# A change to a kernel

A Trainium2 kernel in raw Bass for eight cores. Each change is traced through the code before it is run; then its result is given, and at the end why.

## The inputs

From the reference program:

~~~python
kernel_name = 'mk_seq_postln_d1_jaxref_4096_8fc910'
def setup_inputs(seed: int = 0):
    np.random.seed(seed)
    _w = jnp.asarray
    def _L0_attn_setup():
        import jax, jax.numpy as jnp
        import numpy as np
        import math
        D_MODEL = 2048
        D_STATE = 16
        EXPAND = 2
        D_INNER = D_MODEL * EXPAND
        DT_RANK = math.ceil(D_MODEL / 16)
        BATCH, SEQ_LEN = (2, 512)
        key = jax.random.key(seed)
        ks = jax.random.split(key, 6)
        x = jax.random.normal(ks[0], (BATCH, SEQ_LEN, D_INNER), dtype=jnp.float32)
        A_log = jnp.log(jax.random.uniform(ks[1], (D_INNER, D_STATE), minval=0.5, maxval=16.0, dtype=jnp.float32))
        D = jnp.ones((D_INNER,), dtype=jnp.float32)
        x_proj_w = 0.02 * jax.random.normal(ks[2], (DT_RANK + 2 * D_STATE, D_INNER), dtype=jnp.float32)
        dt_init_std = DT_RANK ** (-0.5)
        dt_proj_w = jax.random.uniform(ks[3], (D_INNER, DT_RANK), minval=-dt_init_std, maxval=dt_init_std, dtype=jnp.float32)
        dt = jnp.exp(jax.random.uniform(ks[4], (D_INNER,), dtype=jnp.float32) * (math.log(0.1) - math.log(0.001)) + math.log(0.001))
        dt = jnp.clip(dt, 0.0001, None)
        dt_proj_b = dt + jnp.log(-jnp.expm1(-dt))
        return {'x': x, 'A_log': A_log, 'D': D, 'x_proj_w': x_proj_w, 'dt_proj_w': dt_proj_w, 'dt_proj_b': dt_proj_b}
    _L0_attn_in = _L0_attn_setup()
    def _L0_ffn_setup():
        import jax, jax.numpy as jnp
        import numpy as np
        QMAX = 127.0
        key = jax.random.key(seed)
        k1, k2 = jax.random.split(key)
        input_act = jax.random.normal(k1, (4, 2048, 4096), dtype=jnp.float32)
        weight = jax.random.normal(k2, (4096, 4096), dtype=jnp.float32) * 0.02
        return {'input_act': input_act, 'weight': weight}
    _L0_ffn_in = _L0_ffn_setup()
    _d = {
        "L0_attn_x": _L0_attn_in["x"],
        "L0_attn_A_log": _L0_attn_in["A_log"],
        "L0_attn_D": _L0_attn_in["D"],
        "L0_attn_x_proj_w": _L0_attn_in["x_proj_w"],
        "L0_attn_dt_proj_w": _L0_attn_in["dt_proj_w"],
        "L0_attn_dt_proj_b": _L0_attn_in["dt_proj_b"],
        "L0_ffn_weight": _L0_ffn_in["weight"],
    }
    _x0 = _d["L0_attn_x"]
    _d["L0_attn_x"] = jax.random.normal(jax.random.fold_in(jax.random.key(seed), 1), (4, 2048, 4096), dtype=_x0.dtype)
    del _x0
    return _d
~~~

## The kernel

This version passes the check below. Parts that the changes do not touch are left out, as marked.

~~~python
from contextlib import ExitStack
import numpy as np
import concourse.bass as bass
import concourse.mybir as mybir
from concourse.bass_utils import run_bass_kernel_spmd
F32 = mybir.dt.float32
BF16 = mybir.dt.bfloat16
F16 = mybir.dt.float16
AF = mybir.ActivationFunctionType
OP = mybir.AluOpType
AX = mybir.AxisListType
MAGIC = 1536.0
EPS = 1e-5
def _build(D, P, L, N, R):
    assert D == 4096 and P == 1024 and L == 1024 and N == 16 and R == 128
    T = P + L
    NT = D // 128
    G = NT * N
    NC8 = L // 128
    XP = R + 2 * N
    NB = D // 128
    NJ = D // 512
    nc = bass.Bass("TRN2", target_bir_lowering=False)
    def dram_in(name, shape, dt=F32):
        return nc.dram_tensor(name, shape, dt, kind="ExternalInput").ap()
    xT = dram_in("xT", [D, T])
    x_own = dram_in("x_own", [L, D])
    alog_in = dram_in("alog", [128, NT * N])
    dvec_in = dram_in("dvec", [128, NT])
    dtb_in = dram_in("dtb", [128, NT])
    xpw_in = dram_in("xpw", [128, NT * XP])
    dtw_in = dram_in("dtw", [R, D])
    W_in = dram_in("W", [D, D])
    identb_in = dram_in("identb", [128, 128], BF16)
    identh_in = dram_in("identh", [128, 128], F16)
    identf_in = dram_in("identf", [128, 128])
    out_hbm = nc.dram_tensor("out", [L, D], F32, kind="ExternalOutput").ap()
    c_hbm = nc.dram_tensor("c_st", [4, L], BF16).ap()
    yT_hbm = nc.dram_tensor("yT_st", [L, D], BF16).ap()
    r_hbm = nc.dram_tensor("r_st", [L, D], F32).ap()
    es = ExitStack()
    with es:
        def sem(name):
            return es.enter_context(nc.semaphore(name))
        l_small, l_xw, l_dw = sem("l_small"), sem("l_xw"), sem("l_dw")
        l_x = [sem(f"l_x{k}") for k in range(4)]
        l_w = [sem(f"l_w{k}") for k in range(5)]
        l_h = [sem(f"l_h{k}") for k in range(6)]
        l_u, l_up = sem("l_u"), sem("l_up")
        l_cst, l_C = sem("l_cst"), sem("l_C")
        l_xp, l_xo = sem("l_xp"), sem("l_xo")
        l_yst = [sem(f"l_yst{k}") for k in range(2)]
        l_xe = [sem(f"l_xe{k}") for k in range(2)]
        l_ye = sem("l_ye")
        l_W = [sem(f"l_W{k}") for k in range(2)]
        l_dch = [sem(f"l_dch{k}") for k in range(4)]
        l_rst = [sem(f"l_rst{k}") for k in range(4)]
        l_rl = [sem(f"l_rl{k}") for k in range(3)]
        l_out = [sem(f"l_out{k}") for k in range(3)]
        p_xproj, p_bt = sem("p_xproj"), sem("p_bt")
        p_dtp, p_c, p_P, p_O, p_y = sem("p_dtp"), sem("p_c"), sem("p_P"), sem("p_O"), sem("p_y")
        p_T, p_F, p_w = sem("p_T"), sem("p_F"), sem("p_w")
        v_xw, v_xc, v_A, v_bc, v_dtin = sem("v_xw"), sem("v_xc"), sem("v_A"), sem("v_bc"), sem("v_dtin")
        v_BT, v_dg, v_dD = sem("v_BT"), sem("v_dg"), sem("v_dD")
        v_R, v_c, v_P, v_O, v_w = sem("v_R"), sem("v_c"), sem("v_P"), sem("v_O"), sem("v_w")
        v_z, v_nm, v_am, v_qs = sem("v_z"), sem("v_nm"), sem("v_am"), sem("v_qs")
        v_wam, v_wqs, v_ev = sem("v_wam"), sem("v_wqs"), sem("v_ev")
        v_tiny = sem("v_tiny")
        v_asc, v_fo, v_r = sem("v_asc"), sem("v_fo"), sem("v_r")
        v_var, v_n = sem("v_var"), sem("v_n")
        a_A, a_xc, a_dtin = sem("a_A"), sem("a_xc"), sem("a_dtin")
        a_exp, a_ln = sem("a_exp"), sem("a_ln")
        a_E, a_dA, a_y = sem("a_E"), sem("a_dA"), sem("a_y")
        a_ssq, a_rs, a_q = sem("a_ssq"), sem("a_rs"), sem("a_q")
        a_wr = sem("a_wr")
        a_wq, a_ev, a_sq, a_fr = sem("a_wq"), sem("a_ev"), sem("a_sq"), sem("a_fr")
        g_dw, g_up, g_uo, g_x, g_w = sem("g_dw"), sem("g_up"), sem("g_uo"), sem("g_x"), sem("g_w")
        g_c = sem("g_c")
        g_d, g_eps, g_xm, g_dd = sem("g_d"), sem("g_eps"), sem("g_xm"), sem("g_dd")
        def sb(stack, name, cols, dt=F32, parts=128):
            return stack.enter_context(nc.sbuf_tensor(name, [parts, cols], dt))
        def pst(stack, name, cols, dt=F32):
            return stack.enter_context(nc.psum_tensor(name, [128, cols], dt))
        identb = sb(es, "identb_sb", 128, BF16)
        identh = sb(es, "identh_sb", 128, F16)
        identf = sb(es, "identf_sb", 128)
# ... lines 87 to 100 left out
        rssq = sb(es, "rssq", NC8 * NJ)
        fst = sb(es, "fst", NC8 * 8)
        esAD = ExitStack()
        dtin = sb(esAD, "dtin", T, BF16)
        dtw16 = sb(esAD, "dtw16", D, BF16)
        A_sb = sb(esAD, "A_sb", G)
        dtb = sb(esAD, "dtb_sb", NT)
        dvec = sb(esAD, "dvec_sb", NT)
        esX = ExitStack()
        alog = sb(esX, "alog_sb", G)
        xwf = sb(esX, "xwf", NT * XP)
        xw16 = sb(esX, "xw16", NT * XP, BF16)
        dwf = sb(esX, "dwf", D)
        xld = [sb(esX, f"xld{k}", T) for k in range(4)]
        xb = [sb(esX, f"xb{k}", T, BF16) for k in range(4)]
        ps_dtin = pst(esX, "ps_dtin", T)
        ps_bc = pst(esX, "ps_bc", T)
        esX.close()
        esD = ExitStack()
        BT = sb(esD, "BT", 2 * NC8 * 32, BF16)
        ones = sb(esD, "ones", 16, BF16)
        tot = [sb(esD, f"tot{k}", 1) for k in range(2)]
        carry = sb(esD, "carry", 2 * N)
        carryZ = sb(esD, "carryZ", 2 * 4)
        dD = [sb(esD, f"dD{k}", 128, BF16) for k in range(2)]
        xp = sb(esD, "xp", P)
        ebuf = sb(esD, "ebuf", 1024)
        dtp = [sb(esD, f"dtp{k}", P) for k in range(2)]
        up = [sb(esD, f"up{k}", P, BF16) for k in range(2)]
        upT = [sb(esD, f"upT{k}", P, BF16) for k in range(2)]
        Er = [sb(esD, f"Er{k}", P, BF16) for k in range(3)]
        Ez = [sb(esD, f"Ez{k}", P, BF16) for k in range(2)]
        wr = [sb(esD, f"wr{k}", P, BF16) for k in range(4)]
        wT = [sb(esD, f"wT{k}", P, BF16) for k in range(5)]
        diagB = sb(esD, "diagB", N * NC8 * 128, BF16)
        diagC = sb(esD, "diagC", N * NC8 * 128, BF16)
        xo = sb(esD, "xo", L)
        dto = [sb(esD, f"dto{k}", L) for k in range(3)]
        uo = sb(esD, "uo", L, BF16)
        Crep = sb(esD, "Crep", 4 * L, BF16)
        gz = [sb(esD, f"gz{k}", L, BF16) for k in range(2)]
        uT = [sb(esD, f"uT{k}", L, BF16) for k in range(2)]
        x16 = [sb(esD, f"x16{k}", L, BF16) for k in range(2)]
        dAr = [sb(esD, f"dAr{k}", L, BF16) for k in range(4)]
        hr = [sb(esD, f"hr{k}", L, BF16) for k in range(5)]
        hT = [sb(esD, f"hT{k}", L, BF16) for k in range(6)]
        yTs = sb(esD, "yTs", 2 * L, BF16)
        yT16 = [yTs[:, k * L : (k + 1) * L] for k in range(2)]
        bcS = yTs[0:32, :]
        ps_I = [pst(esD, f"ps_I{k}", L) for k in range(2)]
        ps_y = pst(esD, "ps_y", L)
        ps_dt = pst(esD, "ps_dt", 512)
        ps_c = pst(esD, "ps_c", 512)
        esD.close()
        esAD.close()
        esF = ExitStack()
        qb2 = sb(esF, "qb2", 2 * D, F16)
        qb = [qb2[:, k * D : (k + 1) * D] for k in range(2)]
# ... lines 159 to 175 left out
        LQ = len(units)
        units += [(NJ - 2, tt) for tt in range(4)] + [(NJ - 1, tt) for tt in range(4)]
        units += [(jg, tt) for tt in range(4, NC8) for jg in (NJ - 2, NJ - 1)]
        NQ = len(units)
        SQ = LQ + 4
        last_q = [units.index((NJ - 1, tt)) for tt in range(NC8)]
        stats_at = {last_q[tt] + 1: tt for tt in range(NC8)}
        norm_at = {last_q[tt] + 2: tt for tt in range(NC8)}
        PL = N + 7
        PZ = PL - 3
        ZN = (2, 6, 10, 14)
        def is_z(k):
            return k % N in ZN
        def nz(k):
            return 4 * (k // N) + sum(1 for z in ZN if z < k % N)
        def nx(k):
            return k - nz(k)
        turned, n_h = [0] * 6, []
        for k in range(G):
            turned[k % 6] += not is_z(k)
            n_h.append(turned[k % 6])
        items, slot_items = [("P", p) for p in range(PZ) if is_z(p)], {}
        for k in range(G):
            here = ([("P", k + PZ)] if k + PZ < G and is_z(k + PZ) else []) + [("O", k)]
            slot_items[k] = here
            items += here
        place = {it: k for k, it in enumerate(items)}
        mm_at, exp_at, ln_at = {}, {}, {}
        for i in range(2, NT):
            for c in range(4):
                mm_at[(i - 2) * N + 2 * c - 3] = (i, c)
                exp_at[(i - 2) * N + 2 * c - 2] = (i, c)
            for half in range(2):
                ln_at[(i - 2) * N + 4 * half + 1] = (i, half)
        diag_order = [("P", z) for z in ZN]
        for k in range(N):
            diag_order += [("B", k)] if k in ZN else [("B", k), ("C", k)]
        diag_at = {it: k for k, it in enumerate(diag_order)}
        y_at, c_at = {}, {}
        for p in range(PL - 4, G):
            if not is_z(p):
                c_at.setdefault(p - PL + 4 + (p % N == 0), []).append(p)
        for k in range(G):
            y_at.setdefault(k - k % N + max(k % N + 3, 5 + (k % N) // 2), []).append(k)
        def sE(tt):
            return (2, 4)[tt] if tt < 2 else tt + 4
        def sW(b):
            return (0, 1, 3, 5)[b] if b < 4 else b + 8
        def kE(tt, grp):
            return 4 * sE(tt) + grp
        def kW(b, grp):
            return 4 * sW(b) + grp
        blk = es.enter_context(nc.Block())
        @blk.sync
        def _(sp):
            sp.dma_start(out=xwf[:], in_=xpw_in[:]).then_inc(l_xw, 16)
            sp.dma_start(out=alog[:], in_=alog_in[:]).then_inc(l_small, 16)
            sp.dma_start(out=dtb[:], in_=dtb_in[:]).then_inc(l_small, 16)
            sp.dma_start(out=dvec[:], in_=dvec_in[:]).then_inc(l_small, 16)
            sp.dma_start(out=identb[:], in_=identb_in[:]).then_inc(l_small, 16)
            sp.dma_start(out=identh[:], in_=identh_in[:]).then_inc(l_small, 16)
            sp.dma_start(out=identf[:], in_=identf_in[:]).then_inc(l_small, 16)
            for i in range(NT):
                k = i % 4
                if i >= 4:
                    if i % 2 == 0:
                        sp.wait_ge(v_xc, (i - 4) // 2 + 1)
                    else:
                        sp.wait_ge(a_xc, (i - 4) // 2 + 1)
                sp.dma_start(out=xld[k][:], in_=xT[i * 128 : (i + 1) * 128, :]).then_inc(l_x[k], 16)
                if i == 3:
                    sp.dma_start(out=dwf[:], in_=dtw_in[:]).then_inc(l_dw, 16)
            sp.wait_ge(v_bc, 1)
            for k, z in enumerate(ZN):
                sp.dma_start(out=c_hbm[k : k + 1, :], in_=bcS[N + z : N + z + 1, P:T]).then_inc(l_cst, 16)
            sp.wait_ge(p_xproj, NT)
            sp.wait_ge(g_dw, 1)
            def load_xp(i):
                if i >= 1:
                    sp.wait_ge(g_up, i)
                sp.dma_start(out=xp[:], in_=xT[i * 128 : (i + 1) * 128, 0:P]).then_inc(l_xp, 16)
            def load_xo(i):
                if i >= 1:
                    sp.wait_ge(g_x, i)
                sp.dma_start(out=xo[:], in_=xT[i * 128 : (i + 1) * 128, P:T]).then_inc(l_xo, 16)
            load_xp(0)
            load_xo(0)
            sp.wait_ge(l_cst, 64)
            sp.dma_start(out=Crep[:], in_=bass.AP(c_hbm.tensor, 0, [[0, 128], [1, 4 * L]])).then_inc(l_C, 16)
            def by_piece(t):
                return t[:].rearrange("p (c d) -> p c d", d=128)
            def turn_u(i):
                sp.wait_ge(g_uo, i + 1)
                if i >= 2:
                    sp.wait_ge(p_O, N * (i - 1))
                sp.dma_start(out=by_piece(uT[i % 2]), in_=uo[:], transpose=True).then_inc(l_u, 16)
            def turn_up(i):
                sp.wait_ge(g_up, i + 1)
                if i >= 2:
                    sp.wait_ge(p_P, 4 * (i - 1))
                sp.dma_start(out=by_piece(upT[i % 2]), in_=up[i % 2][:], transpose=True).then_inc(l_up, 16)
            def turn_w(p):
                k = nx(p)
                if p < PL:
                    sp.wait_ge(v_w, k + 1)
                else:
                    sp.wait_ge(g_w, k + 1 - nx(PL))
                if k >= 5:
                    sp.wait_ge(p_c, k - 4)
                sp.dma_start(out=by_piece(wT[k % 5]), in_=wr[k % 4][:], transpose=True).then_inc(l_w[k % 5], 16)
            def turn_h(g):
                sp.wait_ge(v_O, g + 1)
                if g >= 6:
                    sp.wait_ge(p_y, g - 5)
                sp.dma_start(out=by_piece(hT[g % 6]), in_=hr[g % 5][:], transpose=True).then_inc(l_h[g % 6], 16)
            def store_y(i):
                sp.wait_ge(a_y, i + 1)
                sp.dma_start(
                    out=bass.AP(yT_hbm.tensor, i * 128, [[D, 128], [128 * D, NC8], [1, 128]]),
                    in_=yT16[i % 2],
                ).then_inc(l_yst[i % 2], 16)
            def load_early(k, c):
                cols = slice(c * D // 4, (c + 1) * D // 4)
                if k < 2:
                    sp.dma_start(out=Wn[k][:, cols], in_=W_in[k * 128 : (k + 1) * 128, cols]).then_inc(l_W[k], 16)
                else:
                    sp.dma_start(out=xe[0][:, cols], in_=x_own[0:128, cols]).then_inc(l_xe[0], 16)
            load_xp(1)
            turn_up(0)
            turn_u(0)
            for p in range(PL):
                if not is_z(p):
                    turn_w(p)
                if p == 8:
# ... lines 310 to 312 left out
            for g in range(G):
                i, n = divmod(g, N)
                if not is_z(g):
                    turn_h(g)
                if g + PL < G and not is_z(g + PL):
                    turn_w(g + PL)
                if n == 5 and i + 2 < NT:
                    turn_up(i + 2)
                if n == 5 and i >= 1:
                    store_y(i - 1)
                if n == 8 and i + 1 < NT:
                    turn_u(i + 1)
                if n == 4 and i + 3 < NT:
                    load_xp(i + 3)
                if n == 9 and i + 2 < NT:
                    load_xo(i + 2)
                if g == G - 18:
# ... lines 330 to 338 left out
            def load_x(tt):
                if tt >= 2:
                    sp.wait_ge(a_q, tt - 1)
                sp.dma_start(out=xe[tt % 2], in_=x_own[tt * 128 : (tt + 1) * 128, :]).then_inc(l_xe[tt % 2], 16)
            def load_y(tt):
                if tt >= 1:
                    sp.wait_ge(v_z, tt)
                sp.dma_start(out=ye[:], in_=yT_hbm[tt * 128 : (tt + 1) * 128, :]).then_inc(l_ye, 16)
            def load_r(tt):
                n = NJ - 1 if tt < 4 else NJ - 2
                q = units.index((n - 1, tt))
                sp.wait_ge(l_rst[q % 4], 16 * (q // 4 + 1))
                if tt < 2:
                    sp.wait_ge(a_wq, NB)
                elif tt == 2:
                    sp.wait_ge(p_T, 4 * (NC8 + NB))
                else:
                    sp.wait_ge(l_out[tt % 3], 16 * (tt // 3))
                sp.dma_start(out=rl[tt % 3][:, 0 : n * 512],
                             in_=r_hbm[tt * 128 : (tt + 1) * 128, 0 : n * 512]).then_inc(l_rl[tt % 3], 16)
# ... lines 359 to 371 left out
            def store_r(q):
                jg, tt = units[q]
                sp.wait_ge(v_r, q + 1)
                sp.dma_start(out=r_hbm[tt * 128 : (tt + 1) * 128, jg * 512 : (jg + 1) * 512],
                             in_=dch[q % 4][:]).then_inc(l_rst[q % 4], 16)
# ... lines 377 to 394 left out
            for q in range(1, NQ):
# ... lines 396 to 399 left out
                if q == SQ - 1:
                    for tt in range(3):
                        load_r(tt)
                if q - 2 in norm_at and norm_at[q - 2] + 3 < NC8:
                    load_r(norm_at[q - 2] + 3)
            for tt in range(5, NC8):
# ... lines 406 to 410 left out
        def _(pe):
            pe.wait_ge(v_xw, 1)
            for i in range(NT):
                if i % 2 == 0:
                    pe.wait_ge(v_xc, i // 2 + 1)
                else:
                    pe.wait_ge(a_xc, i // 2 + 1)
                for c in range(T // 512):
# ... lines 419 to 427 left out
            for c in range(2 * NC8):
                mm = pe.matmul(ps_bt[:, c * 32 : (c + 1) * 32], bcS[:, c * 128 : (c + 1) * 128],
                               identb[0:32, 0:32], is_transpose=True, start=True, stop=True)
            mm.then_inc(p_bt, 1)
            def dt_proj(i, c):
                if i == 0 and c == 0:
                    pe.wait_ge(v_dtin, 1)
                    pe.wait_ge(a_dtin, 1)
                    pe.wait_ge(g_dw, 1)
                if 4 * i + c > 0:
                    pe.wait_ge(a_exp, 4 * i + c)
                pe.matmul(ps_dt[:], dtw16[:, i * 128 : (i + 1) * 128], dtin[:, c * 512 : (c + 1) * 512],
                          start=True, stop=True).then_inc(p_dtp, 1)
            def last_state(p):
                i, n = divmod(p, N)
                if p == 0:
                    pe.wait_ge(v_BT, 1)
                if n == 0 and i >= 1:
                    pe.wait_ge(v_c, i)
                k = nx(p)
                pe.wait_ge(l_w[k % 5], 16 * (k // 5 + 1))
                o = (i % 2) * N + n
                for c in range(NC8):
                    mm = pe.matmul(ps_c[:, o : o + 1], wT[k % 5][:, c * 128 : (c + 1) * 128],
                                   BT[:, c * 32 + n : c * 32 + n + 1], start=(c == 0), stop=(c == NC8 - 1))
                mm.then_inc(p_c, 1)
            def free_I(it):
                k = place[it]
                if k >= 2:
                    kind, b = items[k - 2]
                    if kind == "P":
                        pe.wait_ge(v_P, nz(b) + 1)
                    else:
                        pe.wait_ge(v_O, b + 1)
                return ps_I[k % 2]
            def prefix_input(p):
                i, n = divmod(p, N)
                pe.wait_ge(l_up, 16 * (i + 1))
                if i == 0:
                    pe.wait_ge(v_dg, diag_at[("P", n)] + 1)
                ps = free_I(("P", p))
                for c in range(NC8):
                    o = (n * NC8 + c) * 128
                    mm = pe.matmul(ps[:, c * 128 : (c + 1) * 128], upT[i % 2][:, c * 128 : (c + 1) * 128],
                                   diagC[:, o : o + 128], start=True, stop=True)
                mm.then_inc(p_P, 1)
            def scan_input(g):
                i, n = divmod(g, N)
                if n == 0:
                    pe.wait_ge(l_u, 16 * (i + 1))
                if i == 0:
                    pe.wait_ge(v_dg, diag_at[("B", n)] + 1)
                ps = free_I(("O", g))
                for c in range(NC8):
                    o = (n * NC8 + c) * 128
                    mm = pe.matmul(ps[:, c * 128 : (c + 1) * 128], uT[i % 2][:, c * 128 : (c + 1) * 128],
                                   diagB[:, o : o + 128], start=True, stop=True)
                mm.then_inc(p_O, 1)
            def fill(it):
                kind, k = it
                if kind == "P":
                    prefix_input(k)
                else:
                    scan_input(k)
            def sum_states(g):
                i, n = divmod(g, N)
                if n == 0:
                    if i >= 1:
                        pe.wait_ge(a_y, i)
                    pe.wait_ge(g_x, i + 1)
                    pe.wait_ge(v_dD, i + 1)
                    for c in range(NC8):
                        pe.matmul(ps_y[:, c * 128 : (c + 1) * 128], x16[i % 2][:, c * 128 : (c + 1) * 128],
                                  dD[i % 2][:], start=(c % 4 == 0), stop=False)
                if is_z(g):
                    pe.wait_ge(g_c, nz(g) + 1)
                    for c in range(NC8):
                        mm = pe.matmul(ps_y[:, c * 128 : (c + 1) * 128], gz[nz(g) % 2][:, c * 128 : (c + 1) * 128],
                                       identb[:], start=False, stop=(n == N - 1 and c % 4 == 3))
                    mm.then_inc(p_y, 1)
                else:
                    if i == 0:
                        pe.wait_ge(v_dg, diag_at[("C", n)] + 1)
                    pe.wait_ge(l_h[g % 6], 16 * n_h[g])
                    for c in range(NC8):
                        o = (n * NC8 + c) * 128
                        mm = pe.matmul(ps_y[:, c * 128 : (c + 1) * 128], diagC[:, o : o + 128],
                                       hT[g % 6][:, c * 128 : (c + 1) * 128], start=False,
                                       stop=(n == N - 1 and c % 4 == 3))
                    mm.then_inc(p_y, 1)
            for c in range(4):
                dt_proj(0, c)
            for c in range(4):
                dt_proj(1, c)
            ahead = items[: place[("O", 0)] + 1]
            fill(ahead[0])
            fill(ahead[1])
            ahead = ahead[2:]
            for p in range(PL - 4):
                if not is_z(p):
                    last_state(p)
                elif ahead:
                    fill(ahead.pop(0))
            for it in ahead:
                fill(it)
# ... lines 533 to 544 left out
            def free_T(k):
                if k >= 2:
                    if k % 2 == 0:
                        pe.wait_ge(v_ev, k // 2)
                    else:
                        pe.wait_ge(a_ev, k // 2)
            def transpose_q(tt, grp):
                k = kE(tt, grp)
                if grp == 0:
                    pe.wait_ge(a_q, tt + 1)
                free_T(k)
                for c in range(8):
                    o = (grp * 8 + c) * 128
                    mm = pe.matmul(ps_T[k % 2][:, c * 128 : (c + 1) * 128], qb[sE(tt) % 2][:, o : o + 128], identh[:],
                                   is_transpose=True, start=True, stop=True)
                mm.then_inc(p_T, 1)
            def transpose_W(b, grp):
                k = kW(b, grp)
                if grp == 0:
                    pe.wait_ge(a_wq, b + 1)
                free_T(k)
                for c in range(8):
                    o = (grp * 8 + c) * 128
                    mm = pe.matmul(ps_T[k % 2][:, c * 128 : (c + 1) * 128], qb[sW(b) % 2][:, o : o + 128], identh[:],
                                   is_transpose=True, start=True, stop=True)
                mm.then_inc(p_T, 1)
            def ffn(jg, tt, half=None):
                q = units.index((jg, tt))
                if jg == 0:
                    n = 2 * (max(sW(3), sE(tt)) + 1)
                    pe.wait_ge(v_ev, n)
                    pe.wait_ge(a_ev, n)
                elif tt == 0:
                    pe.wait_ge(v_ev, 24 + 8 * jg)
                    pe.wait_ge(a_ev, 24 + 8 * jg)
                if q >= 5:
                    pe.wait_ge(v_fo, q - 4)
                kts = range(NT) if half is None else range(half * NT // 2, (half + 1) * NT // 2)
                for kt in kts:
                    mm = pe.matmul(ps_F[q % 5][:], xqT[:, kt * L + tt * 128 : kt * L + (tt + 1) * 128],
# ... lines 585 to 587 left out
            def spread_scale(jg):
                pe.wait_ge(v_wqs, 4 * jg + 4)
                if jg >= 1:
                    pe.wait_ge(a_wr, jg)
                for c in range(4):
                    b = 4 * jg + c
                    mm = pe.matmul(ps_W[:, c * 128 : (c + 1) * 128], wsc[:, b : b + 1].to_broadcast([128, 128]),
                                   identf[:], is_transpose=True, start=True, stop=True)
                mm.then_inc(p_w, 1)
            def turn_x(tt):
                for grp in range(4):
                    transpose_q(tt, grp)
            def turn_W(b):
                for grp in range(4):
                    transpose_W(b, grp)
# ... lines 603 to 646 left out
        def _(act):
# ... lines 648 to 651 left out
            for i in range(1, NT, 2):
                act.wait_ge(l_x[i % 4], 16 * (i // 4 + 1))
                if i >= 4:
                    act.wait_ge(p_xproj, i - 3)
                act.activation(xb[i % 4][:], xld[i % 4][:], AF.Copy).then_inc(a_xc, 1)
            act.wait_ge(p_xproj, NT)
            act.activation(dtin[:, 0:1024], ps_dtin[:, 0:1024], AF.Copy).then_inc(a_dtin, 1)
            def exp_dt(i, c):
                act.wait_ge(p_dtp, 4 * i + c + 1)
                if c % 2 == 0 and 2 * i + c // 2 > 0:
                    act.wait_ge(a_ln, 2 * i + c // 2)
                act.activation(ebuf[:, (c % 2) * 512 : (c % 2 + 1) * 512], ps_dt[:], AF.Exp,
                               bias=dtb[:, i : i + 1]).then_inc(a_exp, 1)
            def ln_dt(i, half):
                act.wait_ge(a_exp, 4 * i + 2 * half + 2)
                if half == 0:
# ... lines 668 to 671 left out
                    act.activation(dtp[i % 2][:], ebuf[:], AF.Ln, bias=1.0,
                                   accum_out=tot[i % 2][:]).then_inc(a_ln, 1)
                else:
                    if i >= 3:
                        act.wait_ge(a_dA, N * (i - 2))
                        act.wait_ge(g_uo, i - 2)
                    act.activation(dto[i % 3][:], ebuf[:], AF.Ln, bias=1.0).then_inc(a_ln, 1)
            def prepare(i):
                exp_dt(i, 0)
                exp_dt(i, 1)
                ln_dt(i, 0)
                exp_dt(i, 2)
                exp_dt(i, 3)
                ln_dt(i, 1)
            def decay_prefix(p):
                i, n = divmod(p, N)
                if n == 0:
                    act.wait_ge(v_R, i + 1)
                if is_z(p):
                    dst = Ez[nz(p) % 2]
                    if nz(p) >= 2:
                        act.wait_ge(v_P, nz(p) - 1)
                else:
                    k = nx(p)
                    dst = Er[k % 3]
                    if k >= 3:
                        if k - 3 < nx(PL):
                            act.wait_ge(v_w, k - 2)
                        else:
                            act.wait_ge(g_w, k - 2 - nx(PL))
                act.activation(dst[:], dtp[i % 2][:], AF.Exp,
                               scale=A_sb[:, p : p + 1]).then_inc(a_E, 1)
            def decay_own(g):
                i, n = divmod(g, N)
                if n == 0:
                    act.wait_ge(a_ln, 2 * i + 2)
                if g >= 4:
                    act.wait_ge(v_O, g - 3)
                act.activation(dAr[g % 4][:], dto[i % 3][:], AF.Exp,
                               scale=A_sb[:, g : g + 1]).then_inc(a_dA, 1)
            def evac_y(i):
                act.wait_ge(p_y, N * (i + 1))
                if i >= 2:
                    act.wait_ge(l_yst[i % 2], 16 * (i // 2))
                act.activation(yT16[i % 2], ps_y[:], AF.Copy).then_inc(a_y, 1)
            act.wait_ge(v_dtin, 1)
            act.wait_ge(g_dw, 1)
            act.wait_ge(v_A, 1)
            prepare(0)
            for p in range(5):
                decay_prefix(p)
            prepare(1)
            for p in range(5, PL):
                decay_prefix(p)
            decay_own(0)
            decay_own(1)
            decay_own(2)
            exp_dt(*exp_at[-2])
            for g in range(G):
                i, n = divmod(g, N)
                if g + PL < G:
                    decay_prefix(g + PL)
                if g + 3 < G:
                    decay_own(g + 3)
                if i >= 1 and n == 3:
                    evac_y(i - 1)
                if g in exp_at:
                    exp_dt(*exp_at[g])
                if g in ln_at:
                    ln_dt(*ln_at[g])
            evac_y(NT - 1)
            def row_scale(tt):
                act.wait_ge(g_d, tt + 1)
                if sE(tt) >= 2:
                    act.wait_ge(p_T, 4 * (sE(tt) - 1))
                act.activation(qb[sE(tt) % 2][:].bitcast(BF16), xe[tt % 2], AF.Square,
                               accum_out=dssq[:, tt : tt + 1]).then_inc(a_ssq, 1)
                act.wait_ge(a_ssq, tt + 1)
                act.activation(dlnv[:, tt : tt + 1], dssq[:, tt : tt + 1], AF.Ln, scale=1.0 / D,
                               bias=eps_sb[:]).then_inc(a_rs, 1)
                act.wait_ge(a_rs, 2 * tt + 1)
                act.activation(drstd[:, tt : tt + 1], dlnv[:, tt : tt + 1], AF.Exp, scale=-0.5).then_inc(a_rs, 1)
            def quant_x(tt):
                act.wait_ge(v_qs, tt + 1)
                act.activation(qb[sE(tt) % 2][:], xe[tt % 2], AF.Copy, scale=dqs[:, tt : tt + 1],
                               bias=MAGIC).then_inc(a_q, 1)
            def load_W(b):
                act.wait_ge(a_wq, b - 1)
                act.dma_start(out=Wn[b % 2][:], in_=W_in[b * 128 : (b + 1) * 128, :]).then_inc(l_W[b % 2], 16)
            def quant_W(b):
                act.wait_ge(v_wqs, b + 1)
                if sW(b) >= 2:
                    act.wait_ge(p_T, 4 * (sW(b) - 1))
                act.activation(qb[sW(b) % 2][:], Wn[b % 2][:], AF.Copy, scale=wqs[:, b : b + 1],
                               bias=MAGIC).then_inc(a_wq, 1)
                if b + 2 < NB and b not in (1, 2, 3):
                    load_W(b + 2)
            def evac_q(tt, grp):
                k = kE(tt, grp)
                act.wait_ge(p_T, k + 1)
                dst = bass.AP(xqT, grp * 8 * L + tt * 128, [[NT * L, 128], [L, 8], [1, 128]])
                act.activation(dst, ps_T[k % 2][:].rearrange("p (a b) -> p a b", b=128), AF.Copy,
                               bias=-MAGIC).then_inc(a_ev, 1)
            def evac_W(b, grp):
                k = kW(b, grp)
                act.wait_ge(p_T, k + 1)
                if b >= 4 and b < 8:
                    act.wait_ge(a_q, NC8)
                dst = bass.AP(slab[(b // 4) % 2], grp * 8 * 512 + (b % 4) * 128, [[NT * 512, 128], [512, 8], [1, 128]])
                act.activation(dst, ps_T[k % 2][:].rearrange("p (a b) -> p a b", b=128), AF.Copy,
                               bias=-MAGIC).then_inc(a_ev, 1)
            def scale_rows(jg):
                act.wait_ge(p_w, jg + 1)
                if jg >= 2:
                    act.wait_ge(v_fo, NC8 * (jg - 1))
                act.activation(wscR[jg % 2][:], ps_W[:], AF.Copy).then_inc(a_wr, 1)
            def square_r(q):
                jg, tt = units[q]
                act.wait_ge(v_r, q + 1)
                if q >= 2:
                    act.wait_ge(a_sq, q - 1)
                src = dch[q % 4][:] if q < SQ else rl[tt % 3][:, jg * 512 : (jg + 1) * 512]
                o = jg * NC8 + tt
                act.activation(sqj[q % 2][:], src, AF.Square, accum_out=rssq[:, o : o + 1]).then_inc(a_sq, 1)
            def final_scale(tt):
                f = tt * 8
                act.wait_ge(v_var, tt + 1)
                act.activation(fst[:, f + 4 : f + 5], fst[:, f + 3 : f + 4], AF.Ln, bias=eps_sb[:]).then_inc(a_fr, 1)
                act.wait_ge(a_fr, 2 * tt + 1)
                act.activation(fst[:, f + 5 : f + 6], fst[:, f + 4 : f + 5], AF.Exp, scale=-0.5).then_inc(a_fr, 1)
            def store_out(tt):
                act.wait_ge(v_n, tt + 1)
                act.dma_start(out=out_hbm[tt * 128 : (tt + 1) * 128, :], in_=rl[tt % 3]).then_inc(l_out[tt % 3], 16)
# ... lines 805 to 879 left out
        def _(v):
            tiny = [0]
            def step(ins):
                ins.then_inc(v_tiny, 1)
                tiny[0] += 1
                v.wait_ge(v_tiny, tiny[0])
# ... lines 886 to 900 left out
            v.memset(ones[:], 1.0)
            v.tensor_copy(BT[:], ps_c[:].bitcast(BF16)[:, 0:512]).then_inc(v_BT, 1)
            def reverse_sum(i):
                v.wait_ge(a_ln, 2 * i + 1)
                v.wait_ge(g_up, i + 1)
                nc.vector.tensor_tensor_scan(dtp[i % 2][:], bass.AP(ones, 0, [[16, 128], [0, P]]), dtp[i % 2][:], tot[i % 2][:],
                                             OP.mult, OP.subtract).then_inc(v_R, 1)
            def diagonals(it):
                kind, n = it
                k = n if kind == "P" else NC8 * 32 + n if kind == "B" else NC8 * 32 + N + n
                dst = diagB if kind == "B" else diagC
                eye = bass.AP(identb, 0, [[128, 128], [0, NC8], [1, 128]])
                col = bass.AP(BT, k, [[2 * NC8 * 32, 128], [32, NC8], [0, 128]])
                v.tensor_tensor(dst[:, n * L : (n + 1) * L].rearrange("p (c t) -> p c t", t=128), eye, col,
                                OP.mult).then_inc(v_dg, 1)
            def weigh_first(p):
                i, n = divmod(p, N)
                k = nx(p)
                v.wait_ge(a_E, p + 1)
                if n == 0:
                    v.wait_ge(g_up, i + 1)
                if k >= 4:
                    v.wait_ge(l_w[(k - 4) % 5], 16 * ((k - 4) // 5 + 1))
                v.tensor_tensor(wr[k % 4][:], Er[k % 3][:], up[i % 2][:], OP.mult).then_inc(v_w, 1)
            def last_state_z(p):
                i, n = divmod(p, N)
                o = (i % 2) * 4 + ZN.index(n)
                v.wait_ge(a_E, p + 1)
                v.wait_ge(p_P, nz(p) + 1)
                if i >= 2:
                    v.wait_ge(v_O, N * (i - 2) + n + 1)
                E = Ez[nz(p) % 2]
                nc.vector.scalar_tensor_tensor(E[:], E[:], 1.0, ps_I[place[("P", p)] % 2][:],
                                               OP.mult, OP.mult, accum_out=carryZ[:, o : o + 1]).then_inc(v_P, 1)
            def diag_D(i):
                if i >= 2:
                    v.wait_ge(p_y, N * (i - 2) + 1)
                v.tensor_scalar_mul(dD[i % 2][:], identb[:], dvec[:, i : i + 1]).then_inc(v_dD, 1)
            def take_carry(i):
                v.wait_ge(p_c, nx(N * (i + 1)))
                if i >= 2:
                    v.wait_ge(v_O, N * (i - 1))
                o = (i % 2) * N
                v.tensor_copy(carry[:, o : o + N], ps_c[:, o : o + N]).then_inc(v_c, 1)
            def scan(g):
                i, n = divmod(g, N)
                v.wait_ge(a_dA, g + 1)
                v.wait_ge(p_O, g + 1)
                if g >= 5:
                    b = g - 5
                    if is_z(b):
                        v.wait_ge(g_c, nz(b) + 1)
                    else:
                        v.wait_ge(l_h[b % 6], 16 * n_h[b])
                if is_z(g):
                    v.wait_ge(v_P, nz(g) + 1)
                    o = (i % 2) * 4 + ZN.index(n)
                    first = carryZ[:, o : o + 1]
                else:
                    if n == 0:
                        v.wait_ge(v_c, i + 1)
                    o = g % (2 * N)
                    first = carry[:, o : o + 1]
                nc.vector.tensor_tensor_scan(hr[g % 5][:], dAr[g % 4][:], ps_I[place[("O", g)] % 2][:], first,
                                             OP.mult, OP.add).then_inc(v_O, 1)
            v.wait_ge(v_BT, 1)
            for it in diag_order[:4]:
                diagonals(it)
            reverse_sum(0)
            left = diag_order[4:]
            for p in range(PL):
                if not is_z(p):
                    weigh_first(p)
                if p >= 3 and is_z(p - 3):
                    last_state_z(p - 3)
                if p == 11:
                    reverse_sum(1)
                diagonals(left.pop(0))
            for it in left:
                diagonals(it)
            diag_D(0)
            take_carry(0)
            for g in range(G):
                i, n = divmod(g, N)
                if g + PZ < G and is_z(g + PZ):
                    last_state_z(g + PZ)
                scan(g)
                if n == 6 and i + 2 < NT:
                    reverse_sum(i + 2)
                if n == 10 and i + 1 < NT:
                    diag_D(i + 1)
                if n == 13 and i + 1 < NT:
                    take_carry(i + 1)
            def add_y(tt):
                v.wait_ge(l_xe[tt % 2], 16 * (tt // 2 + (1 if tt % 2 else 4)))
                v.wait_ge(l_ye, 16 * (tt + 1))
                nc.vector.scalar_tensor_tensor(xe[tt % 2], xe[tt % 2], 1.0, ye[:], OP.mult, OP.add,
                                               accum_out=zsum[:, tt : tt + 1]).then_inc(v_z, 1)
                v.wait_ge(v_z, tt + 1)
                v.tensor_scalar_mul(nmean[:, tt : tt + 1], zsum[:, tt : tt + 1], -1.0 / D).then_inc(v_nm, 1)
            def absmax_d(tt):
                v.wait_ge(g_d, tt + 1)
                v.reduce_max(damax[:, tt : tt + 1], xe[tt % 2], axis=AX.X,
                             apply_absolute_value=True).then_inc(v_am, 1)
                v.wait_ge(v_am, tt + 1)
                step(v.reciprocal(dqs[:, tt : tt + 1], damax[:, tt : tt + 1]))
                v.tensor_scalar_mul(dqs[:, tt : tt + 1], dqs[:, tt : tt + 1], 127.0).then_inc(v_qs, 1)
            def act_scale(tt):
                v.wait_ge(a_rs, 2 * tt + 2)
                v.tensor_scalar(asc[:, tt : tt + 1], damax[:, tt : tt + 1], drstd[:, tt : tt + 1], 1.0 / 127.0,
                                OP.mult, OP.mult).then_inc(v_asc, 1)
            def absmax_W(b):
                v.wait_ge(l_W[b % 2], 16 * (b // 2 + 4))
                v.reduce_max(wamax[:, b : b + 1], Wn[b % 2][:], axis=AX.X,
                             apply_absolute_value=True).then_inc(v_wam, 1)
                v.wait_ge(v_wam, b + 1)
                step(v.reciprocal(wrec[:, b : b + 1], wamax[:, b : b + 1]))
                v.tensor_scalar_mul(wsc[:, b : b + 1], wamax[:, b : b + 1], 1.0 / 127.0)
                v.tensor_scalar_mul(wqs[:, b : b + 1], wrec[:, b : b + 1], 127.0).then_inc(v_wqs, 1)
            def evac_q(tt, grp):
                k = kE(tt, grp)
                v.wait_ge(p_T, k + 1)
                dst = bass.AP(xqT, grp * 8 * L + tt * 128, [[NT * L, 128], [L, 8], [1, 128]])
                v.tensor_scalar_add(dst, ps_T[k % 2][:].rearrange("p (a b) -> p a b", b=128),
                                    -MAGIC).then_inc(v_ev, 1)
            def evac_W(b, grp):
                k = kW(b, grp)
                v.wait_ge(p_T, k + 1)
                if b >= 4 and b < 8:
                    v.wait_ge(a_q, NC8)
                dst = bass.AP(slab[(b // 4) % 2], grp * 8 * 512 + (b % 4) * 128, [[NT * 512, 128], [512, 8], [1, 128]])
                v.tensor_scalar_add(dst, ps_T[k % 2][:].rearrange("p (a b) -> p a b", b=128),
                                    -MAGIC).then_inc(v_ev, 1)
            def ffn_out(q):
# ... lines 1035 to 1044 left out
                if q < SQ:
                    dst = dch[q % 4][:]
                else:
                    dst = rl[tt % 3][:, jg * 512 : (jg + 1) * 512]
                    if tt < 2:
                        v.wait_ge(a_wq, NB)
                    elif tt == 2:
                        v.wait_ge(p_T, 4 * (NC8 + NB))
                    else:
                        v.wait_ge(l_out[tt % 3], 16 * (tt // 3))
                o = jg * NC8 + tt
                nc.vector.scalar_tensor_tensor(dst, dch[q % 4][:], drstd[:, tt : tt + 1], o16[q % 2][:],
                                               OP.mult, OP.add, accum_out=rsum[:, o : o + 1]).then_inc(v_r, 1)
            def final_stats(tt):
                f = tt * 8
                v.wait_ge(v_r, last_q[tt] + 1)
                v.wait_ge(a_sq, last_q[tt] + 1)
                step(v.reduce_sum(fst[:, f : f + 1], bass.AP(rsum, tt, [[NC8 * NJ, 128], [NC8, NJ]]), axis=AX.X))
                step(v.tensor_scalar_mul(fst[:, f : f + 1], fst[:, f : f + 1], 1.0 / D))
                step(v.reduce_sum(fst[:, f + 1 : f + 2], bass.AP(rssq, tt, [[NC8 * NJ, 128], [NC8, NJ]]), axis=AX.X))
                step(v.tensor_tensor(fst[:, f + 2 : f + 3], fst[:, f : f + 1], fst[:, f : f + 1], OP.mult))
                nc.vector.scalar_tensor_tensor(fst[:, f + 3 : f + 4], fst[:, f + 1 : f + 2], 1.0 / D,
                                               fst[:, f + 2 : f + 3], OP.mult, OP.subtract).then_inc(v_var, 1)
            def final_norm(tt):
                f = tt * 8
                v.wait_ge(a_fr, 2 * tt + 2)
                v.wait_ge(l_rl[tt % 3], 16 * (tt // 3 + 1))
                v.tensor_scalar(rl[tt % 3], rl[tt % 3], fst[:, f : f + 1], fst[:, f + 5 : f + 6],
                                OP.subtract, OP.mult).then_inc(v_n, 1)
# ... lines 1074 to 1146 left out
        def _(g_):
# ... lines 1148 to 1150 left out
            def prefix_u(i):
                g_.wait_ge(a_ln, 2 * i + 1)
                g_.wait_ge(l_xp, 16 * (i + 1))
                if i >= 2:
                    g_.wait_ge(l_up, 16 * (i - 1))
                    g_.wait_ge(v_w, min(nx(N * (i - 1)), nx(PL)))
                    if i >= 3:
                        g_.wait_ge(g_w, nx(N * (i - 1)) - nx(PL))
                g_.tensor_tensor(up[i % 2][:], dtp[i % 2][:], xp[:], OP.mult).then_inc(g_up, 1)
            def own_u(i):
                g_.wait_ge(a_ln, 2 * i + 2)
                g_.wait_ge(l_xo, 16 * (i + 1))
                if i >= 1:
                    g_.wait_ge(l_u, 16 * i)
                g_.tensor_tensor(uo[:], dto[i % 3][:], xo[:], OP.mult).then_inc(g_uo, 1)
            def cast_x(i):
                if i >= 2:
                    g_.wait_ge(p_y, N * (i - 2) + 1)
                g_.tensor_copy(x16[i % 2][:], xo[:]).then_inc(g_x, 1)
            def weigh(p):
                i, n = divmod(p, N)
                k = nx(p)
                g_.wait_ge(a_E, p + 1)
                if n == 0:
                    g_.wait_ge(g_up, i + 1)
                g_.wait_ge(l_w[(k - 4) % 5], 16 * ((k - 4) // 5 + 1))
                g_.tensor_tensor(wr[k % 4][:], Er[k % 3][:], up[i % 2][:], OP.mult).then_inc(g_w, 1)
            def times_C(g):
                z = nz(g)
                if z == 0:
                    g_.wait_ge(l_C, 16)
                if z >= 2:
                    g_.wait_ge(p_y, (z - 2) // 4 * N + ZN[(z - 2) % 4] + 1)
                g_.wait_ge(v_O, g + 1)
                o = (z % 4) * L
                g_.tensor_tensor(gz[z % 2][:], hr[g % 5][:], Crep[:, o : o + L], OP.mult).then_inc(g_c, 1)
# ... lines 1187 to 1202 left out
            def centre(tt):
                g_.wait_ge(v_nm, tt + 1)
                g_.tensor_scalar(xe[tt % 2], xe[tt % 2], 1.0, nmean[:, tt : tt + 1], OP.mult, OP.add).then_inc(g_d, 1)
            def residual(q):
                jg, tt = units[q]
                g_.wait_ge(l_dch[q % 4], 32 * (q // 4 + 1))
                if q < NC8:
                    g_.wait_ge(v_nm, tt + 1)
                g_.tensor_scalar(dch[q % 4][:], dch[q % 4][:], 1.0, nmean[:, tt : tt + 1],
                                 OP.mult, OP.add).then_inc(g_xm, 1)
                g_.wait_ge(g_xm, q + 1)
                g_.tensor_tensor(dch[q % 4][:], dch[q % 4][:], ych[q % 4][:], OP.add).then_inc(g_dd, 1)
# ... lines 1215 to 1222 left out
_NC_CACHE = {}
def kernel(L0_attn_x, L0_attn_A_log, L0_attn_D, L0_attn_x_proj_w,
# ... lines 1225 to 1227 left out
    B, Tfull, Dm = x.shape
    A_log = np.asarray(L0_attn_A_log, np.float32)
    N = A_log.shape[1]
    R = np.asarray(L0_attn_dt_proj_w).shape[1]
    P = Tfull // 2
    L = Tfull // 2
    NT = Dm // 128
# ... lines 1235 to 1238 left out
    def by_tile(a):
        a = np.asarray(a, np.float32).reshape(NT, 128, -1)
        return np.ascontiguousarray(a.transpose(1, 0, 2).reshape(128, -1))
    alog = by_tile(A_log)
    dvec = by_tile(L0_attn_D)
# ... lines 1244 to 1247 left out
    identb = np.eye(128, dtype=np.float32).astype(ml_dtypes.bfloat16)
# ... lines 1249 to 1269 left out
~~~

## The check

Each version is built for the chip and then run in the instruction-level simulator with its race detector on. The run must end, and the outputs must be finite and agree with the reference within bounds. A version can fail by a data race, a semaphore race, a deadlock, NaN or inf, wrong values, a read of memory that it has not written, or a refusal by the build. The simulator fills memory that was never written with NaN and refuses most reads of bytes that still belong to an earlier tile.

## Change 1, to the kernel above

~~~diff
--- before.py
+++ after.py
@@ -61,7 +61,8 @@
         p_dtp, p_c, p_P, p_O, p_y = sem("p_dtp"), sem("p_c"), sem("p_P"), sem("p_O"), sem("p_y")
         p_T, p_F, p_w = sem("p_T"), sem("p_F"), sem("p_w")
         v_xw, v_xc, v_A, v_bc, v_dtin = sem("v_xw"), sem("v_xc"), sem("v_A"), sem("v_bc"), sem("v_dtin")
-        v_BT, v_dg, v_dD = sem("v_BT"), sem("v_dg"), sem("v_dD")
+        v_BT, v_dg = sem("v_BT"), sem("v_dg")
+        a_dg, a_dD = sem("a_dg"), sem("a_dD")
         v_R, v_c, v_P, v_O, v_w = sem("v_R"), sem("v_c"), sem("v_P"), sem("v_O"), sem("v_w")
         v_z, v_nm, v_am, v_qs = sem("v_z"), sem("v_nm"), sem("v_am"), sem("v_qs")
         v_wam, v_wqs, v_ev = sem("v_wam"), sem("v_wqs"), sem("v_ev")
@@ -134,6 +135,7 @@
         wT = [sb(esD, f"wT{k}", P, BF16) for k in range(5)]
         diagB = sb(esD, "diagB", N * NC8 * 128, BF16)
         diagC = sb(esD, "diagC", N * NC8 * 128, BF16)
+        CTf = sb(esD, "CTf", NC8 * N)
         xo = sb(esD, "xo", L)
         dto = [sb(esD, f"dto{k}", L) for k in range(3)]
         uo = sb(esD, "uo", L, BF16)
@@ -208,8 +210,9 @@
             for half in range(2):
                 ln_at[(i - 2) * N + 4 * half + 1] = (i, half)
         diag_order = [("P", z) for z in ZN]
+        act_diags = [k for k in range(N) if k not in ZN][-6:]
         for k in range(N):
-            diag_order += [("B", k)] if k in ZN else [("B", k), ("C", k)]
+            diag_order += [("B", k)] if k in ZN or k in act_diags else [("B", k), ("C", k)]
         diag_at = {it: k for k, it in enumerate(diag_order)}
         y_at, c_at = {}, {}
         for p in range(PL - 4, G):
@@ -495,7 +498,7 @@
                     if i >= 1:
                         pe.wait_ge(a_y, i)
                     pe.wait_ge(g_x, i + 1)
-                    pe.wait_ge(v_dD, i + 1)
+                    pe.wait_ge(a_dD, i + 1)
                     for c in range(NC8):
                         pe.matmul(ps_y[:, c * 128 : (c + 1) * 128], x16[i % 2][:, c * 128 : (c + 1) * 128],
                                   dD[i % 2][:], start=(c % 4 == 0), stop=False)
@@ -506,7 +509,9 @@
                                        identb[:], start=False, stop=(n == N - 1 and c % 4 == 3))
                     mm.then_inc(p_y, 1)
                 else:
-                    if i == 0:
+                    if i == 0 and n in act_diags:
+                        pe.wait_ge(a_dg, act_diags.index(n) + 1)
+                    elif i == 0:
                         pe.wait_ge(v_dg, diag_at[("C", n)] + 1)
                     pe.wait_ge(l_h[g % 6], 16 * n_h[g])
                     for c in range(NC8):
@@ -717,12 +722,26 @@
             act.wait_ge(v_dtin, 1)
             act.wait_ge(g_dw, 1)
             act.wait_ge(v_A, 1)
+            def diag_D(i):
+                if i >= 2:
+                    act.wait_ge(p_y, N * (i - 2) + 1)
+                act.activation(dD[i % 2][:], identb[:], AF.Copy, scale=dvec[:, i : i + 1]).then_inc(a_dD, 1)
+            def diag_C(n):
+                act.wait_ge(v_BT, 2)
+                for c in range(NC8):
+                    o = (n * NC8 + c) * 128
+                    ins = act.activation(diagC[:, o : o + 128], identb[:], AF.Copy, scale=CTf[:, c * N + n : c * N + n + 1])
+                ins.then_inc(a_dg, 1)
             prepare(0)
             for p in range(5):
                 decay_prefix(p)
             prepare(1)
             for p in range(5, PL):
                 decay_prefix(p)
+                if p % 3 == 2 and p // 3 - 2 in range(len(act_diags)):
+                    diag_C(act_diags[p // 3 - 2])
+            diag_C(act_diags[5])
+            diag_D(0)
             decay_own(0)
             decay_own(1)
             decay_own(2)
@@ -735,6 +754,8 @@
                     decay_own(g + 3)
                 if i >= 1 and n == 3:
                     evac_y(i - 1)
+                if n == 10 and i + 1 < NT:
+                    diag_D(i + 1)
                 if g in exp_at:
                     exp_dt(*exp_at[g])
                 if g in ln_at:
@@ -932,10 +953,6 @@
                 E = Ez[nz(p) % 2]
                 nc.vector.scalar_tensor_tensor(E[:], E[:], 1.0, ps_I[place[("P", p)] % 2][:],
                                                OP.mult, OP.mult, accum_out=carryZ[:, o : o + 1]).then_inc(v_P, 1)
-            def diag_D(i):
-                if i >= 2:
-                    v.wait_ge(p_y, N * (i - 2) + 1)
-                v.tensor_scalar_mul(dD[i % 2][:], identb[:], dvec[:, i : i + 1]).then_inc(v_dD, 1)
             def take_carry(i):
                 v.wait_ge(p_c, nx(N * (i + 1)))
                 if i >= 2:
@@ -964,6 +981,8 @@
                 nc.vector.tensor_tensor_scan(hr[g % 5][:], dAr[g % 4][:], ps_I[place[("O", g)] % 2][:], first,
                                              OP.mult, OP.add).then_inc(v_O, 1)
             v.wait_ge(v_BT, 1)
+            v.tensor_copy(CTf[:].rearrange("p (c n) -> p c n", n=N),
+                          bass.AP(BT, NC8 * 32 + N, [[2 * NC8 * 32, 128], [32, NC8], [1, N]])).then_inc(v_BT, 1)
             for it in diag_order[:4]:
                 diagonals(it)
             reverse_sum(0)
@@ -975,10 +994,10 @@
                     last_state_z(p - 3)
                 if p == 11:
                     reverse_sum(1)
-                diagonals(left.pop(0))
+                if left:
+                    diagonals(left.pop(0))
             for it in left:
                 diagonals(it)
-            diag_D(0)
             take_carry(0)
             for g in range(G):
                 i, n = divmod(g, N)
@@ -987,8 +1006,6 @@
                 scan(g)
                 if n == 6 and i + 2 < NT:
                     reverse_sum(i + 2)
-                if n == 10 and i + 1 < NT:
-                    diag_D(i + 1)
                 if n == 13 and i + 1 < NT:
                     take_carry(i + 1)
             def add_y(tt):
~~~

### Trace

**Step 1. Hunks in order.**
- Semaphores: `v_dD` goes; `a_dg` and `a_dD` arrive.
- New `CTf`, 128 fp32 columns (512 bytes), between `diagC` and `xo`.
- `act_diags` is the last six non-`ZN` states. Their ("C", n) entries leave `diag_order`.
- PE `sum_states` waits `a_dD`, and for those n waits `a_dg`.
- ACT gains `diag_D`, `diag_C` and their calls before and inside the main loop.
- DVE loses `diag_D` and its calls, gains a copy BT→CTf that raises `v_BT` to 2, and guards `left.pop`.

**Step 2. Index lists.** Non-`ZN` states are 0,1,3,4,5,7,8,9,11,12,13,15, so `act_diags` = [8,9,11,12,13,15]. `diag_order` has 4 P + 16 B + 6 C = 26 entries. After the first four, `left` holds 22 while `PL` = 23, so the last trip finds it empty and `if left:` covers that.

On ACT, `p % 3 == 2` holds at 5, 8, 11, 14, 17, 20, giving indices −1, 0, 1, 2, 3, 4. The −1 is outside `range(6)`. `diag_C(act_diags[5])` follows the loop. `a_dg` therefore rises in the order 8,9,11,12,13,15, matching `act_diags.index(n) + 1`. Every diagC block has one writer: z from ("P", z), 0,1,3,4,5,7 from ("C", n), the rest from ACT.

**Step 3. CTf contents.** The source starts at 8·32+16 = 272, steps 32 for 8 chunks and 1 for 16 states; its last element is 272+224+15 = 511 of 512. The old column start for C was `NC8 * 32 + N + n`, also step 32. Destination `p (c n)` puts (c, n) at c·16+n, and ACT reads `CTf[:, c * N + n : c * N + n + 1]`. First use n=8, c=0: column 8; last n=15, c=7: column 127. Values are bf16 widened to fp32, multiplied by identity entries and written as bf16, so they stay exact.

**Step 4. Is CTf ready for ACT, and BT for the copy?** The BT copy increments `v_BT`; DVE runs `v.wait_ge(v_BT, 1)` before the new copy, which the DRAIN warning for same-engine reads demands. `act.wait_ge(v_BT, 2)` precedes the ACT reads. PE's `v_BT` ≥ 1 is met only by the first increment, and DVE issues the second after waiting for the first, so the threshold stays unambiguous.

**Step 5. Operand legality.** ACT reads SBUF bf16 and writes SBUF bf16, with a [128,1] fp32 pointer scale. `quant_x` already uses `AF.Copy` with the pointer scale `dqs`. The Trainium skill's ScalarE page lists scale as an immediate or a per-partition pointer, and copy as filler in every table set, so the Exp/Ln tables are not displaced.

**Step 6. One increment for eight writes.** `ins.then_inc(a_dg, 1)` sits on c=7 only. Could c=0..6 still be writing? The Trainium skill's PSUM page calls the ScalarE queue strict FIFO with engine updates firing on completion. On DVE the passing code has the same shape: `wsc` has no increment and PE reads it after the following `v_wqs`. That is DVE evidence, so a small doubt remains for ACT.

**Step 7. dD on ACT.** `diag_D(i+1)` runs at g = 16i+10. For i=0 it writes dD[1] without a wait. For i=1 it writes dD[0] after `p_y` ≥ 1; the D matmuls of tile 0 precede that first increment on PE. For i=30 it writes dD[1] after `p_y` ≥ 465, i.e. `sum_states(464)`, tile 29, the previous user. PE takes `a_dD` ≥ i+1 before each use. The writes total 32 and the last wait is 32.

dvec and identb arrive through `l_small`. ACT's wait for it lies in lines left out, though ACT already reads `dtb` from the same group, whose unordered completions are only distinguishable at the full 96. ACT also waits `v_dtin` and `v_A`.

**Step 8. Can the moved work deadlock?** Before `prepare(0)` nothing is added. `diag_C(8)` at p=8 needs only the second `v_BT`, which DVE issues before any diagonal, with no ACT dependence after the earlier projections. `diag_D(0)` has no wait. PE's first `sum_states(0)` also needs `l_h[0]`, hence `scan(0)`, hence `decay_own(0)`, which ACT issues after `diag_D(0)`; the new wait thus asks nothing later than an existing one.

In the main loop, `evac_y(i-1)` at n=3 waited `p_y` ≥ 16i, so at n=10 the request for 16(i−1)+1 is already met. PE needs `a_dD` ≥ i+2 only at `sum_states(16(i+1))`. No cycle appears.

**Step 9. Waits lost with DVE's diag_D.** Only `p_y` ≥ 16(i−2)+1 goes. Does DVE reuse anything PE reads in `sum_states`? `hr` reuse has `l_h` or `g_c`; `carry` and `ps_c` have `p_c`; diagC is not rewritten. PE also loses transitive knowledge of DVE through `v_dD`: the B, P and six remaining C blocks each have their own `v_dg` wait at i=0, and `free_I` waits `v_P` or `v_O`.

**Step 10. Space and shifted addresses.** esAD is 4096+8192+2048+128+128 = 14592. esD before the change: 1792 for BT through dD, 53248 for xp through wT, 65536 for the diagonals, 73728 for xo through yTs; 194304. The resident part shows 1024 + 512, plus left-out lines; the small statistics named in use come to about 1056. The estimate is 211488, and 212000 with CTf, against about 208 KiB. It fits by about 1 KiB, though the left-out lines make it an estimate.

esX is 2048+20480+10240+16384+32768+16384 = 98304, while CTf begins at esD offset 120576. Nothing shifted meets esX. ACT's diagC blocks start at 87808+16384 = 104192, also clear. dD (offsets 1280..1792) lies over `alog`, which is consumed before `v_A`.

In the later phase, `qb2` covers dvec and dD; ACT itself writes it after `evac_y(NT - 1)`. The esF tiles are partly left out, but the prefix buffers the early loads can safely reuse (xp to wT) lie before CTf and do not move.

**Step 11. Weighing.** No missing order, wrong index or unwritten operand was found. The riskiest new access is ACT's read of CTf, closed by `act.wait_ge(v_BT, 2)`; next is the dD rewrite, closed by `p_y`. Residual doubt is the SBUF margin and the unseen tail layout. The forecast is that the version passes.

Verdict before the run: it passes the check (chance of passing: 88 in 100).

### Result

The version passed the check. It also gave the right result on a Trainium2 chip.

## Why change 1 passed

A near version failed with a data race:

~~~text
RaceCondition: Single-core race (core 0)
WRITE(Wn0) without proper synchronization with prior op WRITE(dD1) which is Activation instruction #1326, but this WRITE is only synchronized with Activation instructions through #1325. The current op is SDMA packets on HWDGE queue of SP (qSPDynamicHW) engines 0,1,2,3,4,5,6,7,8,9,10,11,12,13,14,15 (#958 on engine 0).
Prior Instruction I-24755 : ACT Activation out=[dt.bfloat16@dD1_set:[[128, 128], [1, 128]]] in=[dt.bfloat16@identb_sb_set:[[128, 128], [1, 128]], 0, dt.float32@dvec_sb_set+31:[[32, 128], [1, 1]], 0] func=ActivationFunctionType.Copy  update:S[a_dD]++1
[cut]
~~~

From that version to this one:

~~~diff
--- before.py
+++ after.py
@@ -121,5 +121,4 @@
         BT = sb(esD, "BT", 2 * NC8 * 32, BF16)
         ones = sb(esD, "ones", 16, BF16)
-        CTf = sb(esD, "CTf", NC8 * N)
         tot = [sb(esD, f"tot{k}", 1) for k in range(2)]
         carry = sb(esD, "carry", 2 * N)
@@ -137,4 +136,5 @@
         diagB = sb(esD, "diagB", N * NC8 * 128, BF16)
         diagC = sb(esD, "diagC", N * NC8 * 128, BF16)
+        CTf = sb(esD, "CTf", NC8 * N)
         xo = sb(esD, "xo", L)
         dto = [sb(esD, f"dto{k}", L) for k in range(3)]
~~~

The weakest place is where `dD` lies when the next phase's loads begin early. `diag_D(31)` is issued at g = 490, and PE still needs `dD[1]` at `sum_states(496)`. `load_early` fills `Wn[0]` from SP; its calls are in left-out lines, probably those after `if g == G - 18:`, so an unordered overlap could damage live data.

Counted from the start of `esAD`, `qb2` takes 2·4096·2 = 16384 bytes from the same base. `esAD` holds 14592 bytes; BT through carryZ take 1280 with `tot` padded to 32 bytes each, so `dD` is 15872..16384 and ends inside `qb2`. Unpadded it ends at 16328. ACT itself writes `qb2` later, after `evac_y(NT - 1)`.

The near version put `CTf`, 512 bytes, before `tot`. `dD[1]` then becomes 16640..16896, past `qb2`. The message names that pair: WRITE(Wn0) against WRITE(dD1), with `dvec_sb_set+31`, so it is `diag_D(31)`, instruction #1326, while the load is ordered only through #1325. Moving `CTf` behind `diagC` puts `dD` back. The order of the `esF` tiles after `qb2` is left out; the message shows that Wn0 overlapped. The deciding rule comes from code and message: a reused address needs an ordered last access. The chip run was correct for this version; no chip run of the near version is shown.

The trace in hindsight. The forecast was right. Step 10 decided it with "`qb2` covers dvec and dD" and the remark that xp to wT "do not move". Recounted with `tot` padded: 14592 + 1792 = 16384, which is exactly the size of `qb2`, so nothing of `dD` reaches beyond it. Step 11 nevertheless ranked the CTf read first and did not name the zero margin at `dD`.

The result settles the SBUF margin, which rested on left-out lines, and the unseen tail layout. It also settles step 7's guess about the unseen ACT wait on `l_small`, and step 6's doubt over one increment for eight writes, as far as the simulator's checks and the one correct chip run go.

To carry over. When a small buffer is added among stacked allocations and another buffer's writer moves to a different engine, add up the shifted offsets against the next phase's tiles, and check that each early load whose bytes overlap that other buffer is ordered after its last access, the new writer's last write included.
